# A change to a kernel

A Trainium2 kernel in raw Bass. Each change is traced through the code before it is run; then its result is given, and at the end why.

## The inputs

From the reference program:

~~~python
kernel_name = 'mk_cond_seq_d2_seqx_r4_4821d2'
~~~

The reference program's inputs, by name, type and shape:

~~~text
x: float32 [8, 512, 256]
cond_256: float32 [8, 64]
L0_cond_norm_w: float32 [256, 64]
L0_cond_up_w: float32 [2048, 256]
L0_cond_down_w: float32 [256, 1024]
L1_cond_attn_gamma_w: float32 [256, 64]
L1_cond_attn_beta_w: float32 [256, 64]
L1_cond_W_q: float32 [256, 256]
L1_cond_W_k: float32 [256, 256]
L1_cond_W_v: float32 [256, 256]
L1_cond_W_o: float32 [256, 256]
L1_cond_attn_alpha_w: float32 [256, 64]
L1_cond_ffn_gamma_w: float32 [256, 64]
L1_cond_ffn_beta_w: float32 [256, 64]
L1_cond_gate_w: float32 [1024, 256]
L1_cond_hidden_w: float32 [1024, 256]
L1_cond_out_w: float32 [256, 1024]
L1_cond_out_b: float32 [256]
L1_cond_ffn_alpha_w: float32 [256, 64]
~~~

## The kernel

This version passes the check below. Parts that the changes do not touch are left out, as marked.

~~~python
import concourse.bass as bass
from concourse import mybir
from contextlib import ExitStack
def cond_seq_kernel(nc, x_tok, xT, condT, vec_wT, up_wT, down_wT, wqT, wkT, wvT, woT, gate_wT, hidden_wT,
                    out_wT, out_b, out):
    f32 = mybir.dt.float32
    f32r = mybir.dt.float32r
    bf16 = mybir.dt.bfloat16
    ALU = mybir.AluOpType
    ACT = mybir.ActivationFunctionType
    AX = mybir.AxisListType
    P = 128
    B = condT.shape[1]
    C = condT.shape[0]
    D = vec_wT.shape[2]
    KD = D // P
    S = xT.shape[0] * P // B
    T = S // P
    FF = down_wT.shape[0]
    KF = FF // P
    NH = gate_wT.shape[1] // P
    HD = 16
    G = 4
    J = 4
    GP = G // 2
# ... lines 26 to 30 left out
    ROWS = 3 * HD
    SROWS = ROWS + 2
    ctx = ExitStack()
    with ctx:
        def sb(stack, name, shape, dt=f32, side="left"):
            return stack.enter_context(nc.sbuf_tensor(name, shape, dt, side=side))
        def sem(name):
            return ctx.enter_context(nc.semaphore(name))
# ... lines 39 to 43 left out
        single = [ctx.enter_context(nc.psum_tensor(f"bank{i}", [P, W], f32)) for i in range(6)]
        raw_pair = ctx.enter_context(nc.psum_tensor("raw_pair", [P, 2, W], f32))
        psum = [s[:] for s in single] + [raw_pair[:, half, :] for half in range(2)]
# ... lines 47 to 51 left out
        gate_w = [sb(ctx, f"gate_w{i}", [P, KD, NH * P], f32r) for i in range(2)]
        hidden_w = [sb(ctx, f"hidden_w{i}", [P, KD, NH * P], f32r) for i in range(2)]
        out_w = [sb(ctx, f"out_w{i}", [P, NH, D], f32r) for i in range(2)]
# ... lines 55 to 57 left out
        wo = [sb(ctx, f"wo{i}", [P, GP, D], f32r) for i in range(2)]
        x_in = sb(ctx, "x_in", [P, T, KD, P])
        xa_part = [sb(ctx, f"xa_part{i}", [P, KD, S], f32r) for i in range(2)]
# ... lines 61 to 69 left out
        o_st = sb(staged, "o_st", [P, GP, D], side="right")
        staged.close()
        q_stack = sb(ctx, "q_stack", [P, 2 * G, S], f32r, side="right")
        k_stack = sb(ctx, "k_stack", [P, 2 * G, S], f32r, side="right")
        split = sb(ctx, "split", [P, 8, S], f32r, side="right")
# ... lines 75 to 82 left out
        out_st = up_st[:, 1, :].rearrange("p (k n) -> p k n", k=NH)
# ... lines 84 to 101 left out
        alpha_stored = sem("alpha_stored")
        down_steps = sem("down_steps")
        mean_summed = sem("mean_summed")
        late = [(q_st, wq, wqT), (k_st, wk, wkT), (v_st, wv, wvT), (o_st, wo, woT),
# ... lines 106 to 117 left out
        up_val_done = sem("up_val_done")
        gelu_done = sem("gelu_done")
        h_done = sem("h_done")
# ... lines 121 to 126 left out
        x1_done = sem("x1_done")
# ... lines 128 to 135 left out
        CREDIT1 = {x_split: 1, x_scaled: 2, gelu_done: 2, h_done: 2, quantised: 1, down_done: 2, x1_done: 4, ms_done: 1, rstd_done: 2, ms2_done: 1,
# ... lines 137 to 140 left out
        ones_ready = sem("ones_ready")
# ... lines 142 to 148 left out
        pair_free = [sem("bank_a_free"), sem("bank_b_free")]
# ... lines 150 to 163 left out
        score_full = sem("score_full")
        exp_done = sem("exp_done")
# ... lines 166 to 187 left out
        CREDIT2 = {pair_free[0]: 1, pair_free[1]: 1, raw_read: 1, exp_done: 1, pv_done: 2, o_read: 1, on_low: 1,
                   shift_loaded: 1, prod_low: 1, q_in_low: 1, f_in_low: 2,
                   x2_done[0]: 1, x2_done[1]: 1, y_done: 2, y_stored[0]: 1, y_stored[1]: 1}
        def credited(s, value):
            return value + CREDIT1.get(s, CREDIT2.get(s, 0))
# ... lines 193 to 217 left out
        gate_bank = psum[0:2]
        val_bank = psum[2:4]
        down_bank = psum[5]
        xn_bank = psum[4]
        UP, TURN, DOWN, NORM, STORE = 1, 3, 3, 4, 5
        STEPS = B * T + STORE
        def load_tile(sp, n):
# ... lines 225 to 233 left out
            if live(n, 0):
                if n > T:
                    sp.wait_ge(x1_done, credited(x1_done, n - T))
                sp.dma_start(xt[:, n % (T + 1), :], x_tok[n // T, n % T * P:(n % T + 1) * P, :]) \
                    .then_inc(xt_loaded[n % (T + 1)], 16)
        def act_tile(act, n):
            def act_gelu(j):
# ... lines 241 to 243 left out
                act.wait_ge(h_done, credited(h_done, 2 * m + j - 1))
                nc.scalar.activation(gelu[:, j, :], gate_bank[j][:], ACT.Gelu, scale=rstd[:, m % 2:m % 2 + 1]) \
                    .then_inc(gelu_done, 1)
            if live(n, NORM):
                m = n - NORM
                act.wait_ge(x1_done, credited(x1_done, m + 1))
# ... lines 250 to 286 left out
        def pool_tile(pool, n):
            if live(n, 0):
                if n >= 2:
                    pool.wait_ge(up_val_done, 2 * n - 2)
# ... lines 291 to 293 left out
                pool.wait_ge(gelu_done, credited(gelu_done, 2 * n - 2))
                pool.wait_ge(h_done, credited(h_done, 2 * n - 2))
# ... lines 296 to 304 left out
        def pe_tile(pe, n):
# ... lines 306 to 316 left out
            def up_gate(j):
                up(j, 0, gate_bank, FF, gelu_done, up_gate_done)
            def up_value(j):
                up(j, 1, val_bank, 0, h_done, up_val_done)
# ... lines 321 to 326 left out
            if live(n, DOWN):
# ... lines 328 to 331 left out
                pe.wait_ge(x1_done, credited(x1_done, m))
# ... lines 333 to 346 left out
        def dve_tile(dve, n):
            if live(n, 0):
                dve.wait_ge(x_scaled, credited(x_scaled, n + 1))
                if n >= 2:
                    dve.wait_ge(up_val_done, 2 * n - 2)
# ... lines 352 to 355 left out
            def gate(j):
                m = n - UP
                dve.wait_ge(up_val_done, 2 * m + j + 1)
                dve.wait_ge(gelu_done, credited(gelu_done, 2 * m + j + 1))
                nc.vector.scalar_tensor_tensor(h[:, j * W:(j + 1) * W], val_bank[j][:],
                                               rstd[:, m % 2:m % 2 + 1], gelu[:, j, :], ALU.mult, ALU.mult) \
                    .then_inc(h_done, 1)
# ... lines 363 to 369 left out
            if live(n, DOWN):
# ... lines 371 to 377 left out
                nc.vector.scalar_tensor_tensor(x1t[:, m % T, :], down_bank[:, 0:D], dequant[:, m % 2:m % 2 + 1],
                                               xt[:, m % (T + 1), :], ALU.mult, ALU.add).then_inc(x1_done, 1)
# ... lines 380 to 384 left out
            if live(n, UP):
                m = n - UP
                gate(1)
                dve.wait_ge(h_done, credited(h_done, 2 * m + 2))
# ... lines 389 to 418 left out
        def store_alphas_sp(sp):
            sp.wait_ge(alpha_done, 3)
            sp.dma_start(alpha_dram, alpha_sb[:].rearrange("b a n -> b (a n)")).then_inc(alpha_stored, 16)
        def load_late_sp(sp, numbers):
            for n in numbers:
# ... lines 424 to 427 left out
                wo_rows = woT.rearrange("(g e j d) n -> e j d g n", g=GP, e=2, j=J)
                for j in range(J):
                    for e in range(2):
                        row = 32 * j + HD * e
                        sp.dma_start(o_st[row:row + HD, :, :], wo_rows[e, j]).then_inc(weight_loaded[n], 16)
# ... lines 433 to 481 left out
        def vector_pe(v, k):
            return nc.tensor.matmul(psum[7][:, (v * KD + k) * B:(v * KD + k + 1) * B],
# ... lines 484 to 489 left out
        def vectors_pe(pe):
# ... lines 491 to 496 left out
            for v in range(2):
                last = nc.tensor.matmul(psum[6][0:B, v * D:(v + 1) * D], cond_sb[:], vec_w[:, 5 + v, :],
                                        start=True, stop=True)
            last.then_inc(vectors_done, 1)
        def mean_pe(pe):
            pe.wait_ge(consts_ready, 4)
            pe.wait_ge(down_steps, 1)
            nc.tensor.matmul(psum[5][:, 0:1], ones[:], absum[:], start=True, stop=True).then_inc(mean_summed, 1)
        def vectors_view():
            return psum[7][:, 0:5 * KD * B].rearrange("p (v b) -> p b v", b=B)
# ... lines 507 to 514 left out
        def alphas_dve(dve):
            dve.wait_ge(vectors_done, 3)
            dve.wait_ge(small_loaded, 16 * 2)
            nc.vector.tensor_copy(alpha_sb[:, 0:2, :], psum[6][0:B, :].rearrange("b (a n) -> b a n", a=2)) \
# ... lines 519 to 531 left out
        def down_mean_dve(dve):
            dve.wait_ge(mean_summed, 1)
            nc.vector.tensor_scalar(mean[:], psum[5][:, 0:1], 1.0 / (FF * D), 1e-5, ALU.mult, ALU.max) \
# ... lines 535 to 546 left out
            dve.wait_ge(down_steps, 5)
            nc.vector.tensor_scalar(down_q[:], down_st[:], ROUND, None, ALU.subtract).then_inc(down_steps, 1)
        def phase1_program(eng, tile_step, before):
            for n in range(STEPS):
                before(eng, n)
                tile_step(eng, n)
        PIECES = [(n, part) for n in range(7) for part in range((1, 1, 1, 1, 4, 4, 4)[n])]
        def pieces_at(n):
            return [i for i in range(len(PIECES)) if n == (3 + i if i < 2 else 5 + (i - 2) // 2)]
# ... lines 556 to 562 stand in the diff
        def before_sp(sp, n):
            if n == 1:
                load_up_sp(sp)
            elif n == 2:
                load_down_sp(sp)
                load_late_sp(sp, (0, 1, 2, 3))
            elif n == 3:
                sp.wait_ge(up_low, len(CHUNKS))
                load_late_sp(sp, (4, 5))
            elif n == T + 2:
                sp.wait_ge(down_steps, 6)
                load_late_sp(sp, (6,))
            elif n == 2 * T:
                store_alphas_sp(sp)
            elif n == XA_AT:
                for s in range(2):
                    sp.wait_ge(xa_stored[s], credited(xa_stored[s], 2 * 16))
                load_xa_sp(sp, 0)
            elif n == XA_NEXT_AT:
                for s in range(2):
# ... lines 583 to 588 stand in the diff
                    sp.wait_ge(pair_free[w], credited(pair_free[w], 1))
                    stack_dma(sp, 0, w, half, r)
        def before_act(act, n):
            if n == 0:
                load_small_act(act)
            elif n == 1:
                for i in range(len(CHUNKS)):
                    up_high_act(act, i)
            for i in pieces_at(n):
                late_high_act(act, i)
            if n == SPLIT_AT:
                split_xa_act(act, 0)
            for w in range(2):
                if n == QK_AT[w] + 1:
# ... lines 603 to 610 stand in the diff
        def before_pool(pool, n):
            if n == 0:
                constants_pool(pool)
            for i in pieces_at(n - 1):
                late_low_pool(pool, i)
# ... lines 616 to 621 stand in the diff
        def before_pe(pe, n):
            if n == 0:
                scale_pe(pe)
            elif n == 4:
                vectors_pe(pe)
            for w in range(2):
                if n == QK_AT[w]:
                    pe.wait_ge(par_ready, 2)
                    pe.wait_ge(alpha_done, 3)
                    qk_pe(pe, 0, 0, w, 0, psum[6 + w])
                if n == HALF_AT:
# ... lines 633 to 648 stand in the diff
            elif n == 1:
                for i in range(len(CHUNKS)):
                    up_low_dve(dve, i)
            elif n == STORE:
                vectors_dve(dve)
                alphas_dve(dve)
            for w in range(2):
# ... lines 656 to 671 stand in the diff
        x1_in = sb(ctx, "x1_in", [P, T, D])
        xf_part = [sb(ctx, f"xf_part{i}", [P, KD, S], f32r) for i in range(2)]
        x2 = sb(ctx, "x2", [P, T, D])
        o_sb = sb(ctx, "o_sb", [P, S])
        o_tok = sb(ctx, "o_tok", [P, S])
        o_pair = sb(ctx, "o_pair", [P, S])
        inv_sum = sb(ctx, "inv_sum", [P, S // 32, 1])
        ss3 = sb(ctx, "ss3", [P, T])
        ms3 = sb(ctx, "ms3", [P, T])
# ... lines 681 to 683 left out
        score_bank = psum[0:3]
        ab = psum[3:5]
        o_bank = psum[5]
        SOFTMAX_SCALE = HD ** -0.5
# ... lines 688 to 690 left out
        HALVES = 2 * G * T
        SHIFTS = 8 * 16
        STACK = 12 * 16
        RESERVED = NH - 2
        def staging(m, w, early=False):
            if m == 0 or early:
                return split[:, 2 + w, :], split[:, 6 + w, :]
            return hid[0][:, RESERVED + w, :], hid[1][:, RESERVED + w, :]
        PROJECTION = [(a, m, k) for k in range(KD) for a, m in PARTS]
        def qk_pe(pe, c, m, w, use, bank=None):
            bank = ab[w] if bank is None else bank
            pe.wait_ge(q_in_low, credited(q_in_low, c + 1))
            pe.wait_ge(pair_free[w], credited(pair_free[w], use))
# ... lines 704 to 708 left out
        def qk_act(act, m, w, use, bank=None, early=False):
# ... lines 710 to 713 left out
        def qk_dve(dve, m, w, n, bank=None, early=False):
# ... lines 715 to 717 left out
            nc.vector.scalar_tensor_tensor(low, bank[:], SOFTMAX_SCALE if w == 0 else 1.0, high.bitcast(f32),
                                           ALU.mult, ALU.subtract).then_inc(pair_free[w], 1)
        def stack_dma(eng, m, w, half, r, early=False):
            part = ((0, 0, 1), (0, 1, 0))[w][r]
            eng.dma_start((q_stack, k_stack)[w][64 * half + r:64 * half + ROWS:ROWS // HD, G * m:G * m + G, :]
                          .bitcast(f32), staging(m, w, early)[part][64 * half:64 * half + 64, :].bitcast(f32)) \
                .then_inc(stacked[m], 16)
        def stack_sp(sp, m, uses, scores=None, all_rows=False, early=False):
            for w in range(2):
                sp.wait_ge(pair_free[w], credited(pair_free[w], uses[w] + 1))
                if scores is not None:
                    sp.wait_ge(score_full, scores)
                for r in range(ROWS // HD - (2 if w == 1 and not all_rows else 0)):
                    for half in range(2):
                        stack_dma(sp, m, w, half, r, early)
        def stack_act(act, m, half, use, scores=None):
            act.wait_ge(pair_free[1], credited(pair_free[1], use + 1))
            if scores is not None:
                act.wait_ge(score_full, scores)
            for r in range(ROWS // HD - 2, ROWS // HD):
                stack_dma(act, m, 1, half, r)
        def v_pe(pe, c, m, use):
            pe.wait_ge(q_in_low, credited(q_in_low, c + 1))
            pe.wait_ge(pair_free[m], credited(pair_free[m], use))
# ... lines 742 to 747 left out
        def v_act(act, c, m, use):
            act.wait_ge(pv_done, credited(pv_done, c * 16))
            act.wait_ge(pair_full[m], use + 1)
            nc.scalar.activation(v_ext[:, m * HALF:(m + 1) * HALF, :, 0:HD],
                                 ab[m][:].rearrange("p (t h d) -> p t h d", t=HALF, d=HD), ACT.Copy) \
                .then_inc(pair_free[m], 1)
# ... lines 754 to 797 left out
        def shift_dma(eng, g, part, i):
# ... lines 799 to 801 left out
            eng.dma_start(dst[:, :, :, i, :].bitcast(f32), shift_rows[first:first + J * T, :]) \
                .then_inc(shift_loaded, 16)
        def shift_sp(sp, b, g, blocks=P // 32):
            sp.wait_ge(shift_turned, b * G + (g + 1))
            for part in range(2):
                for i in range(blocks):
                    shift_dma(sp, g, part, i)
# ... lines 809 to 828 left out
        def values_pe(pe, b, g, kt, v_use=None):
            if v_use is not None:
                m = kt // HALF
                pe.wait_ge(pair_free[m], credited(pair_free[m], v_use[m] + 1))
# ... lines 833 to 835 left out
            for j in range(J):
                last = nc.tensor.matmul(o_bank[32 * j:32 * j + HD + 1, :], v_ext[:, kt, J * g + j, :],
# ... lines 838 to 843 left out
        def sums_dve(dve, b, g):
# ... lines 845 to 847 left out
            nc.vector.transpose(o_tok[:], o_bank[:]).then_inc(o_read, 1)
        def divide_dve(dve, b, g):
            blocks = o_tok[:].rearrange("p (q d) -> p q d", d=32)
            dve.wait_ge(o_read, credited(o_read, b * G + (g + 1)))
            nc.vector.reciprocal(inv_sum[:], blocks[:, :, HD:HD + 1]).then_inc(norm_steps, 1)
            dve.wait_ge(norm_steps, b * (2 * G) + (2 * g + 1))
            pairs = o_pair[:].rearrange("p (q e d) -> p q e d", e=2, d=HD)
            nc.vector.tensor_tensor(pairs[:, :, g % 2, :], blocks[:, :, 0:HD],
                                    inv_sum[:].broadcast_to([P, S // 32, HD]), ALU.mult).then_inc(norm_steps, 1)
        def turn_dve(dve, b, gp):
            dve.wait_ge(norm_steps, b * (2 * G) + (4 * gp + 4))
            dve.wait_ge(on_low, credited(on_low, b * GP + gp))
            nc.vector.transpose(o_sb[:], o_pair[:]).then_inc(on_done, 1)
        def normalise_act(act, b, gp, wo_use=None):
            act.wait_ge(on_done, b * GP + (gp + 1))
            if wo_use is not None:
                act.wait_ge(pair_free[1], credited(pair_free[1], wo_use + 1))
            nc.scalar.activation(split[:, gp, :], o_sb[:], ACT.Copy).then_inc(on_high, 1)
        def normalise_pool(pool, b, gp):
            pool.wait_ge(on_high, b * GP + (gp + 1))
# ... lines 868 to 875 left out
        def wo_pe(pe, c, t, use):
            m = t // HALF
            if t == 0:
                pe.wait_ge(on_low, credited(on_low, c * GP + GP))
            if t % HALF == 0:
                pe.wait_ge(pair_free[m], credited(pair_free[m], use))
            steps = [(a, wp, gp) for gp in range(GP) for a, wp in PARTS]
            for i, (a, wp, gp) in enumerate(steps):
                last = nc.tensor.matmul(ab[m][:, (t % HALF) * D:(t % HALF + 1) * D],
                                        split[:, 4 * a + gp, t * P:(t + 1) * P], wo[wp][:, gp, :],
# ... lines 886 to 888 left out
        def wo_dve(dve, c, m, use):
# ... lines 890 to 892 left out
            nc.vector.tensor_tensor(by_tiles(scratch[m]), bank_view(m),
                                    aalpha[:].unsqueeze(1).broadcast_to([P, HALF, D]), ALU.mult) \
                .then_inc(pair_free[m], 1)
        def x2_dve(dve, c, m, use, rows=None):
# ... lines 897 to 899 left out
            dve.wait_ge(pair_free[m], credited(pair_free[m], use + 1))
# ... lines 901 to 936 left out
        def xf_pe(pe, c, use, normed=None):
            pe.wait_ge(xn3_done, 2 * c + 2)
            for k in range(KD):
                pe.wait_ge(pair_free[k], credited(pair_free[k], use[k]))
# ... lines 941 to 946 left out
        def xf_dve(dve, c, use, splits):
# ... lines 948 to 950 left out
            nc.vector.tensor_scalar(x_in[:, :, 0, :], ab[0][:].rearrange("p (t n) -> p t n", t=T),
                                    affine[:, 0:1], affine[:, KD:KD + 1], ALU.mult, ALU.add).then_inc(pair_free[0], 1)
        def xf_act(act, c, use, splits):
# ... lines 954 to 960 left out
            nc.scalar.activation(x_in[:, :, 1, :], ab[1][:].rearrange("p (t n) -> p t n", t=T), ACT.Identity,
                                 bias=affine[:, KD + 1:KD + 2], scale=affine[:, 1:2]).then_inc(pair_free[1], 1)
        def xf_pool(pool, c, use, order):
            for k in order:
                pool.wait_ge(pair_free[k], credited(pair_free[k], use[k] + 1))
# ... lines 966 to 968 left out
        def work_bank(n, f, spare):
            return psum[n] if spare and f % 2 == 1 else ab[n]
        def hidden_pe(pe, c, n, f, use, spare=False):
            order = (0, 1) if spare else (1, 0)
            pe.wait_ge(f_in_high, KD * (c + 1))
            pe.wait_ge(pair_free[n], credited(pair_free[n], use + (max(f - 1, 0) if spare else f)))
# ... lines 975 to 981 left out
        def gate_act(act, c, f, use, spare=False):
            act.wait_ge(pair_full[0], use + (f + 1))
            if f > 0:
                act.wait_ge(pair_free[1], credited(pair_free[1], use + f))
            nc.scalar.activation(scratch[0][:], work_bank(0, f, spare)[:], ACT.Tanh, scale=0.5).then_inc(tanh_done, 1)
        def gate_dve(dve, c, f, spare=False):
            dve.wait_ge(tanh_done, c * NH + (f + 1))
            nc.vector.scalar_tensor_tensor(scratch[0][:], scratch[0][:], 1.0, work_bank(0, f, spare)[:], ALU.add, ALU.mult) \
                .then_inc(pair_free[0], 1)
        def product_dve(dve, c, f, use, spare=False):
            dve.wait_ge(pair_free[0], credited(pair_free[0], use + (f + 1)))
            dve.wait_ge(prod_low, credited(prod_low, c * NH + f))
            dve.wait_ge(pair_full[1], use + (f + 1))
            nc.vector.scalar_tensor_tensor(scratch[1][:], scratch[0][:], 0.5, work_bank(1, f, spare)[:], ALU.mult, ALU.mult) \
                .then_inc(pair_free[1], 1)
        def product_act(act, c, f, use, staged):
            if f == RESERVED:
                act.wait_ge(stacked[1], staged * STACK)
            act.wait_ge(pair_free[1], credited(pair_free[1], use + (f + 1)))
            nc.scalar.activation(hid[0][:, f, :], scratch[1][:], ACT.Copy).then_inc(prod_high, 1)
        def product_pool(pool, c, f):
            pool.wait_ge(prod_high, c * NH + (f + 1))
            nc.gpsimd.tensor_tensor(hid[1][:, f, :], scratch[1][:], hid[0][:, f, :].bitcast(f32), ALU.subtract) \
                .then_inc(prod_low, 1)
        def out_pe(pe, c, t, half, use):
            m = t // HALF
            if half == 0 and t % HALF == 0:
                pe.wait_ge(pair_free[m], credited(pair_free[m], use))
            pe.wait_ge(prod_low, credited(prod_low, c * NH + NH // 2 * (half + 1)))
            steps = [(a, wp, f) for f in range(NH) for a, wp in PARTS]
            n = len(steps) // 2
            for i in range(half * n, half * n + n):
                a, wp, f = steps[i]
                last = nc.tensor.matmul(ab[m][:, (t % HALF) * D:(t % HALF + 1) * D], hid[a][:, f, t * P:(t + 1) * P],
# ... lines 1016 to 1018 left out
        def out_dve(dve, c, m, use):
            dve.wait_ge(fscale_loaded, (c + 1) * 16)
            dve.wait_ge(prod_low, credited(prod_low, c * NH + NH))
            dve.wait_ge(pair_full[m], use + 1)
            nc.vector.tensor_tensor(by_tiles(scratch[m]), bank_view(m),
                                    fscale[:].unsqueeze(1).broadcast_to([P, HALF, D]), ALU.mult).then_inc(pair_free[m], 1)
        def out_pool(pool, c, m, use):
            pool.wait_ge(x2_biased, c + 1)
            pool.wait_ge(pair_free[m], credited(pair_free[m], use + 1))
# ... lines 1028 to 1033 stand in the diff
            return {"xf": 6, "ffn": 8, "out": 24} if following else {"xf": 7, "ffn": 9, "out": 25}
        def plan(ffn, following):
            table = [[] for _ in range(HALVES)]
            if ffn:
# ... lines 1038 to 1048 stand in the diff
                at_h = stages(following)
                table[at_h["xf"]] = [("xf",)]
                for f in range(NH):
                    table[at_h["ffn"] + 2 * f] = [("gate", f)]
                    table[at_h["ffn"] + 2 * f + 1] = [("hidden", f)]
                for n, pieces in enumerate(OUT_PIECES if following else OUT_PIECES[:LAST_PIECES]):
                    table[at_h["out"] + n] = [("out", t, half) for t, half in pieces]
            return table
        def uses(ffn, following):
            order = ["qk1"] * ffn + ["v"] + ["wo"] * ffn + ["qk0"] * (following > 0) + ["xf"] * ffn
            at = {stage: (n, n) for n, stage in enumerate(order)}
            n = len(order)
            at["hidden"] = n
            at["out"] = n + NH
            return at, (n + NH + 1 if ffn else n)
# ... lines 1064 to 1071 stand in the diff
            for i in range(FILL):
                nc.tensor.matmul(ab[1][:], wo[0][:, i % GP, 0:P], wo[1][:, 0:2, :].rearrange("p g n -> p (g n)"),
                                 start=(i == 0), stop=(i == FILL - 1))
        def fill_last_pe(pe, h, u, at):
            if h == LAST_FILLS[0]:
                pe.wait_ge(pair_free[0], credited(pair_free[0], u + at["wo"][0] + 1))
            for i in range(LAST_FILL):
                nc.tensor.matmul(ab[0][:], wo[0][:, i % GP, 0:P], wo[1][:, 0:2, :].rearrange("p g n -> p (g n)"),
                                 start=(i == 0), stop=(i == LAST_FILL - 1))
        def fill_pe(pe, h, u, at, count):
            if h == FILL_FIRST:
                pe.wait_ge(pair_free[0], credited(pair_free[0], u + at["v"][0] + 1))
            if h == FILL_NEXT:
                pe.wait_ge(pair_free[0], credited(pair_free[0], u + at["qk0"][0] + 1))
            for i in range(count):
                nc.tensor.matmul(ab[0][:], wo[0][:, i % GP, 0:P], wo[1][:, 0:2, :].rearrange("p g n -> p (g n)"),
                                 start=(i == 0), stop=(i == count - 1))
        BEFORE = 2
        USES_FIRST, USES_LOOP = uses(False, 2)[1], uses(True, 2)[1]
        def last_of(b, g):
            return (b, g - 1) if g > 0 else (b - 1, G - 1)
        def excursion_pe(pe, b, h, ffn, following):
            g, kt = h // 2 // T, h // 2 % T
            rb, rg, e = raw_at(b, h + AHEAD)
            raws = following or h + AHEAD < RAWS * G
            for x in range(2):
                score_pe(pe, b, g, kt, 2 * (h % 2) + x)
                if raws and ffn:
# ... lines 1100 to 1116 stand in the diff
                if not following and h in LAST_FILLS:
                    fill_last_pe(pe, h, u, at)
                for p in table[h]:
                    if p[0] == "qk":
                        qk_pe(pe, b if p[1] == 1 else b + 1, p[1], p[2], u + at[f"qk{p[1]}"][p[2]])
                    elif p[0] == "v":
                        v_pe(pe, b, p[1], u + at["v"][p[1]])
                    elif p[0] == "wo":
                        wo_pe(pe, b - 1, p[1], u + at["wo"][p[1] // HALF])
                    elif p[0] == "xf":
                        xf_pe(pe, b - 1, both(u, at["xf"]))
                    elif p[0] == "out":
# ... lines 1129 to 1137 stand in the diff
                    if p[0] == "gate":
                        gate_act(act, b - 1, p[1], u + at["hidden"])
                    elif p[0] == "qk" and p[1:] != (1, 0):
                        if not ffn and p[2] == 0:
                            act.wait_ge(stacked[1], STACK)
                        qk_act(act, p[1], p[2], u + at[f"qk{p[1]}"][p[2]])
                for x in range(2):
                    exp_act(act, b, g, kt, 2 * (h % 2) + x)
                for p in done:
                    if p[0] == "hidden":
                        product_act(act, b - 1, p[1], u + at["hidden"], b + 1)
                if ffn and h == 0:
# ... lines 1150 to 1158 stand in the diff
                for m in range(2):
                    if ffn and h == WO_AT + 1 + m:
                        squares_act(act, b - 1, m)
                if ffn and h == WO_AT + 3:
                    normed_act(act, b - 1)
                if ffn and h == at_h["xf"]:
                    xf_act(act, b - 1, both(u, at["xf"]), b + 2 if following else b + 1)
                if not ffn and h % RAWS == RAWS - 3:
# ... lines 1167 to 1175 stand in the diff
                    if p in (("qk", 1, 1), ("qk", 0, 1)):
                        qk_dve(dve, p[1], 1, 4 * b + (2 if p[1] == 1 else 4))
                    elif p[0] == "wo" and p[1] % HALF == HALF - 1:
                        wo_dve(dve, b - 1, p[1] // HALF, u + at["wo"][p[1] // HALF])
                        if p[1] == T - 1:
                            x2_dve(dve, b - 1, 1, u + at["wo"][1])
                    elif p[0] == "hidden":
                        product_dve(dve, b - 1, p[1], u + at["hidden"])
                    elif p[0] == "out" and p[1] % HALF == HALF - 1 and p[2] == 1:
# ... lines 1185 to 1188 left out
                if h < HALVES and (following or h + AHEAD < RAWS * G):
# ... lines 1190 to 1196 left out
                if ffn and h == WO_AT + 1:
                    x2_dve(dve, b - 1, 0, u + at["wo"][0])
                if ffn and h == WO_AT + 3:
                    normed_dve(dve, b - 1)
                if ffn and h == at_h["xf"] + 1:
                    xf_dve(dve, b - 1, both(u, at["xf"]), b + 2 if following else b + 1)
                for p in done:
                    if p[0] == "gate":
                        gate_dve(dve, b - 1, p[1])
                    elif p == ("qk", 0, 0):
                        qk_dve(dve, 0, 0, 4 * b + 4)
                if h < HALVES and h % 8 == 0 and (g > 0 or ffn):
                    sums_dve(dve, *last_of(b, g))
                if h == 0 and ffn:
                    divide_dve(dve, *last_of(b, g))
                if ffn and h == 0:
                    qk_dve(dve, 1, 0, 4 * b + 2)
                if h == 0 and ffn:
                    turn_dve(dve, b - 1, GP - 1)
                if h % 8 == 1 and g > 0:
# ... lines 1217 to 1223 stand in the diff
                done = table[h - 1] if h > 0 else []
                if ffn and h == 1:
# ... lines 1226 to 1232 stand in the diff
                if ffn and h == at_h["xf"]:
                    xf_pool(pool, b - 1, both(u, at["xf"]), (1, 0))
                    bias_pool(pool, b - 1)
                for p in done:
                    if p[0] == "hidden":
                        product_pool(pool, b - 1, p[1])
                    elif p[0] == "out" and p[1] % HALF == HALF - 1 and p[2] == 1:
                        out_pool(pool, b - 1, p[1] // HALF, u + at["out"])
        def sp_x1(sp, c):
            sp.dma_start(x1_in[:], x1_dram[c].rearrange("t p n -> p t n")).then_inc(x1_loaded, 16)
            sp.dma_start(aalpha[:], alpha_dram[c, 0:D].partition_broadcast(P)).then_inc(aalpha_loaded, 16)
        def sp_fbias(sp, c):
            sp.dma_start(fbias[:], alpha_dram[c, 2 * D:3 * D].partition_broadcast(P)).then_inc(fbias_loaded, 16)
        def sp_fscale(sp, c):
            sp.wait_ge(y_done, credited(y_done, 2 * c))
            sp.dma_start(fscale[:], alpha_dram[c, D:2 * D].partition_broadcast(P)).then_inc(fscale_loaded, 16)
        def sp_store(sp, c):
            for m in range(2):
# ... lines 1251 to 1257 stand in the diff
            blocks = P // 32 if ffn else P // 64
            shift_sp(sp, b, 1, blocks)
            if ffn:
                sp.wait_ge(f_in_low, credited(f_in_low, b * KD))
            sp_x1(sp, b)
            if following > 1:
                sp.wait_ge(q_in_low, credited(q_in_low, b + 2))
                load_xa_sp(sp, b + 2)
            if ffn:
                sp.wait_ge(x2_biased, b)
            sp_fbias(sp, b)
            shift_sp(sp, b, 2, blocks)
            if following:
                stack_sp(sp, 0, both(u, at["qk0"]), b * 64 + 32)
            if ffn:
                sp_fscale(sp, b - 1)
            shift_sp(sp, b, 3, blocks)
            if following:
                shift_sp(sp, b + 1, 0, blocks)
            if ffn:
                sp_store(sp, b - 1)
        END = BEFORE + USES_FIRST + (B - 2) * USES_LOOP + uses(True, 0)[1]
        LAST_OUT = BEFORE + USES_FIRST + (B - 2) * USES_LOOP + uses(True, 0)[0]["out"]
# ... lines 1281 to 1288 stand in the diff
            for t in range(T):
                sp.wait_ge(x1_stored[t], credited(x1_stored[t], B * 16))
        def sp_after(sp):
            sp_fscale(sp, B - 1)
            for t in range(T):
                sp.wait_ge(out_added, t + 1)
                sp.dma_start(out[B - 1, t * P:(t + 1) * P, :], x1_in[:, t, :]).then_inc(out_stored, 16)
            for m in range(2):
# ... lines 1297 to 1300 left out
        def act_after(act):
            normalise_act(act, B - 1, GP - 1)
            for m in range(2):
                squares_act(act, B - 1, m, x1_in)
            normed_act(act, B - 1, x1_in, last_normed_rows)
            xf_act(act, B - 1, (END + 1, END + 1), B)
            for f in range(NH):
                gate_act(act, B - 1, f, END + 2, True)
# ... lines 1309 to 1316 stand in the diff
            rstd_pool(pool, B - 1)
            xf_pool(pool, B - 1, (END + 1, END + 1), (0, 1))
            bias_pool(pool, B - 1, x1_in)
            for f in range(NH):
# ... lines 1321 to 1330 stand in the diff
                                 start=(i == 0), stop=(i == count - 1))
        def last_out_pe(pe, t, half):
            pe.wait_ge(prod_low, credited(prod_low, (B - 1) * NH + NH // 2 * (half + 1)))
            steps = [(a, wp, f) for f in range(NH) for a, wp in PARTS]
            n = len(steps) // 2
            for i in range(half * n, half * n + n):
                a, wp, f = steps[i]
                last = nc.tensor.matmul(LAST_BANKS[t][:, 0:D], hid[a][:, f, t * P:(t + 1) * P], out_w[wp][:, f, :],
# ... lines 1339 to 1341 left out
        def pe_after(pe):
# ... lines 1343 to 1348 left out
            fill_last(pe, 10)
            xf_pe(pe, B - 1, (END + 1, END + 1), last_normed_rows)
            fill_last(pe, 12)
            for f in range(NH):
                for n in range(2):
                    hidden_pe(pe, B - 1, n, f, END + 2, True)
            for half in range(2):
                for t in range(T):
# ... lines 1357 to 1364 stand in the diff
            scaled = (o_tok, o_pair)[t % 2][:, 0:D]
            nc.vector.tensor_tensor(scaled, LAST_BANKS[t][:, 0:D], fscale[:], ALU.mult).then_inc(out_scaled, 1)
            dve.wait_ge(x2_biased, B)
            dve.wait_ge(out_scaled, t + 1)
            nc.vector.tensor_tensor(x1_in[:, t, :], x1_in[:, t, :], scaled, ALU.add).then_inc(out_added, 1)
        def dve_after(dve):
            normalise_dve(dve, B - 1, G - 1)
            out_dve(dve, B - 2, 1, LAST_OUT)
# ... lines 1373 to 1375 left out
            affine_dve(dve, B - 1)
            mean_dve(dve, B - 1)
            normed_dve(dve, B - 1, x1_in, last_normed_rows)
            xf_dve(dve, B - 1, (END + 1, END + 1), B)
            for f in range(NH):
                gate_dve(dve, B - 1, f, True)
                product_dve(dve, B - 1, f, END + 2, True)
            for t in range(T):
# ... lines 1384 to 1390 stand in the diff
                batch(eng, B - 2 + n, BEFORE + USES_FIRST + (B - 3 + n) * USES_LOOP, True, 1 - n)
            after(eng)
        with nc.Block() as block:
            @block.sync
            def _(sp):
                phase2_program(sp, sp_before, sp_batch, sp_after)
            @block.scalar
            def _(act):
                phase2_program(act, act_before, act_batch, act_after)
            @block.gpsimd
            def _(pool):
                phase2_program(pool, pool_before, pool_batch, pool_after)
            @block.tensor
            def _(pe):
                phase2_program(pe, pe_before, pe_batch, pe_after)
            @block.vector
            def _(dve):
                phase2_program(dve, dve_before, dve_batch, dve_after)
# ... lines 1409 to 1439 left out
~~~

## The check

Each version is built for the chip and then run in the instruction-level simulator with its race detector on. The run must end, and the outputs must be finite and agree with the reference within bounds. A version can fail by a data race, a semaphore race, a deadlock, NaN or inf, wrong values, a read of memory that it has not written, or a refusal by the build. The simulator fills memory that was never written with NaN and refuses most reads of bytes that still belong to an earlier tile. The race detector takes semaphore waits and drains, with what follows from them, as order. Queue order serves between TensorE's matmuls and transposes, except in the row-tile case below; on another engine it does not order a compute instruction's write after an earlier compute instruction's read, whatever the distance. It also counts as data races, when nothing orders them, two engines on one PSUM bank and 32-partition quadrant, reads included; two matmuls from different row tiles of one tiling mode into one bank and quadrant; and two Pool instructions in which different Q7 cores both read or both write the same 16 partitions, the cores being counted from each operand's start partition. A wait on an engine's compute instruction covers its earlier compute instructions. Most reads of SBUF or PSUM bytes last written under another tensor's name are refused, padding included.

## Change 1, to the kernel above

~~~diff
--- before.py
+++ after.py
@@ -556,7 +556,7 @@
         XA_AT, SPLIT_AT, ONES_AT, QK_AT, STACK_AT = 11, 13, (15, 16), (16, 17), 19
         RAWS_AT, XA_NEXT_AT = 23, 17
         HALF_AT, HALF_BANK = B * T + DOWN - 1, (psum[3], psum[2])
-        DRAIN_FILL = 6
+        EARLY, SHIFT_AT = 3, B * T
         def raws_before(n):
             return (n - RAWS_AT,) if 0 <= n - RAWS_AT < AHEAD else ()
         STACK_SP = [(0, half, r) for half in range(2) for r in range(ROWS // HD)] + [(1, half, 0) for half in range(2)]
@@ -583,6 +583,9 @@
                     sp.wait_ge(xa_stored[s], credited(xa_stored[s], 4 * 16))
                 sp.wait_ge(q_in_low, credited(q_in_low, 1))
                 load_xa_sp(sp, 1)
+            elif n == SHIFT_AT:
+                sp.wait_ge(alpha_stored, 16)
+                shift_sp(sp, 0, 0)
             elif 0 <= n - STACK_AT < 4:
                 sp.wait_ge(stack_ones, 2)
                 for w, half, r in STACK_SP[2 * (n - STACK_AT):2 * (n - STACK_AT) + 2]:
@@ -603,8 +606,12 @@
                     act.wait_ge(alpha_stored, 16)
                     qk_act(act, 0, w, 0, psum[6 + w])
                 if n == HALF_AT + w:
+                    if w == 0:
+                        act_batch(act, 0, BEFORE, False, 2, (0,))
                     act.wait_ge(stacked[0], STACK)
                     qk_act(act, 1, w, 1, HALF_BANK[w], True)
+            if HALF_AT < n < HALF_AT + EARLY:
+                act_batch(act, 0, BEFORE, False, 2, (n - HALF_AT,))
             if n in (STACK_AT, STACK_AT + 1):
                 act.wait_ge(stack_ones, 2)
                 stack_act(act, 0, n - STACK_AT, 0)
@@ -616,6 +623,9 @@
             for k in range(KD):
                 if n == SPLIT_AT + 1 + k:
                     split_first_pool(pool, k)
+            if n == HALF_AT:
+                pool.wait_ge(up_val_done, 2 * B * T)
+                nc.gpsimd.memset(v_ext[:, :, :, HD:HD + 1], 1.0).then_inc(ones_ready, 1)
             for half in range(2):
                 if n == ONES_AT[half]:
                     nc.gpsimd.memset(k_stack[:, G * half:G * (half + 1), :].bitcast(f32), 1.0).then_inc(stack_ones, 1)
@@ -633,16 +643,15 @@
                     if w == 0:
                         pe.wait_ge(gelu_done, credited(gelu_done, 2 * B * T))
                         pe.wait_ge(h_done, credited(h_done, 2 * B * T))
+                        pe_batch(pe, 0, BEFORE, False, 2, (0,))
                     qk_pe(pe, 0, 1, w, 1, HALF_BANK[w])
-            if n > HALF_AT:
-                drain_fill_pe(pe)
+            if HALF_AT < n < HALF_AT + EARLY:
+                if n == HALF_AT + 1:
+                    pe.wait_ge(pair_free[1], credited(pair_free[1], 2))
+                pe_batch(pe, 0, BEFORE, False, 2, (n - HALF_AT,))
             for e in raws_before(n):
                 for half in (1, 0):
                     raw_pe(pe, *raw_at(0, e), half)
-        def drain_fill_pe(pe):
-            for i in range(DRAIN_FILL):
-                nc.tensor.matmul(psum[0][:], wo[0][:, i % GP, 0:P], wo[1][:, 0:2, :].rearrange("p g n -> p (g n)"),
-                                 start=(i == 0), stop=(i == DRAIN_FILL - 1))
         def before_dve(dve, n):
             if n == 0:
                 scale_dve(dve)
@@ -656,16 +665,22 @@
                 if n == QK_AT[w] + 1:
                     qk_dve(dve, 0, w, 0, psum[6 + w])
                 if n == HALF_AT + w:
+                    if w == 0:
+                        dve_batch(dve, 0, BEFORE, False, 2, (0,))
                     qk_dve(dve, 1, w, 2, HALF_BANK[w], True)
+            if HALF_AT < n < HALF_AT + EARLY:
+                if n == HALF_AT + 1:
+                    nc.vector.memset(o_bank[:], 0.0)
+                dve_batch(dve, 0, BEFORE, False, 2, (n - HALF_AT,))
             for e in raws_before(n):
                 b, g, r = raw_at(0, e)
                 maximum_dve(dve, b, g, r)
                 if r == RAWS - 1:
                     shift_dve(dve, b, g)
         phase1.close()
-        hid = [sb(ctx, f"hid{i}", [P, NH, S], f32r) for i in range(2)]
         v_ext = sb(ctx, "v_ext", [P, T, G * J, HD + 1])
         probs = sb(ctx, "probs", [P, 2 * J, S])
+        hid = [sb(ctx, f"hid{i}", [P, NH, S], f32r) for i in range(2)]
         aalpha = sb(ctx, "aalpha", [P, D])
         fscale = sb(ctx, "fscale", [P, D])
         fbias = sb(ctx, "fbias", [P, D])
@@ -1028,6 +1043,7 @@
             nc.gpsimd.tensor_tensor(halves(x2, m), halves(x2, m), by_tiles(scratch[m]), ALU.add).then_inc(y_done, 1)
         WO_AT = 2
         QK0_AT, TO_STACK = (4, 5), 16
+        V_FIRST, QK0_FIRST = (1, 3), (7, 9)
         OUT_PIECES = ([(0, 0)], [(2, 0)], [(0, 1)], [(1, 0)], [(1, 1)], [(2, 1)], [(3, 0)], [(3, 1)])
         LAST_PIECES = 5
         def stages(following):
@@ -1038,11 +1054,11 @@
                 table[0] = [("qk", 1, 0), ("qk", 1, 1)]
                 table[1] = [("v", 0), ("v", 1)]
             else:
-                table[0] = [("v", 0)]
-                table[1] = [("v", 1)]
+                for m in range(2):
+                    table[V_FIRST[m]] = [("v", m)]
             if following:
                 for w in range(2):
-                    table[QK0_AT[w]] = [("qk", 0, w)]
+                    table[(QK0_AT if ffn else QK0_FIRST)[w]] = [("qk", 0, w)]
             if ffn:
                 table[WO_AT] = [("wo", 0), ("wo", 1)]
                 table[WO_AT + 1] = [("wo", 2), ("wo", 3)]
@@ -1064,8 +1080,8 @@
         def both(u, stage):
             return tuple(u + n for n in stage)
         FILL = 3
-        LONG_FILLS = {6: 2, 20: 7}
-        FILL_FIRST, FILL_NEXT = 3, QK0_AT[1] + 1
+        LONG_FILLS = {20: 7}
+        FILL_FIRST, FILL_NEXT = V_FIRST[1] + 2, QK0_FIRST[1] + 2
         LAST_FILLS, LAST_FILL = (4, 5, 6), 2
         def fill_behind_pe(pe, u, at):
             pe.wait_ge(pair_free[1], credited(pair_free[1], u + at["xf"][1] + 1))
@@ -1100,17 +1116,22 @@
                     raw_pe(pe, rb, rg, e, 1 - x)
                 elif raws:
                     raw_half_pe(pe, rb, rg, e, 1 - x, h)
-        def pe_batch(pe, b, u, ffn, following):
+        def pe_batch(pe, b, u, ffn, following, hs=None):
             table, at = plan(ffn, following), uses(ffn, following)[0]
-            for h in range(HALVES):
+            for h in hs or range(HALVES):
+                if h == HALVES:
+                    break
                 excursion_pe(pe, b, h, ffn, following)
-                if not ffn and h == 1:
+                if not ffn and h == 2:
+                    pe.wait_ge(x1_done, credited(x1_done, B * T))
+                    pe.wait_ge(ones_ready, 1)
+                if not ffn and h == V_FIRST[1]:
                     pe.wait_ge(xa_done, credited(xa_done, B * T))
                 n = h // 2
                 if h % 2 == 0 and (n > 0 or ffn):
                     pb, pg = last_of(b, n // T) if n % T == 0 else (b, n // T)
                     values_pe(pe, pb, pg, (n - 1) % T, both(u, at["v"]) if n in (1, 1 + HALF) else None)
-                if not ffn and not table[h] and (h % 2 == 1 or h in LONG_FILLS):
+                if not ffn and h >= EARLY and not table[h] and (h % 2 == 1 or h in LONG_FILLS):
                     fill_pe(pe, h, u, at, LONG_FILLS.get(h, FILL))
                 if ffn and following and h == stages(following)["xf"] + 1:
                     fill_behind_pe(pe, u, at)
@@ -1129,9 +1150,9 @@
                         out_pe(pe, b - 1, p[1], p[2], u + at["out"])
                     else:
                         hidden_pe(pe, b - 1, 0 if p[0] == "gate" else 1, p[1], u + at["hidden"])
-        def act_batch(act, b, u, ffn, following):
+        def act_batch(act, b, u, ffn, following, hs=None):
             table, at, at_h = plan(ffn, following), uses(ffn, following)[0], stages(following)
-            for h in range(HALVES):
+            for h in hs or range(HALVES):
                 g, kt = h // 2 // T, h // 2 % T
                 done = table[h - 1] if h > 0 else []
                 for p in done:
@@ -1150,9 +1171,10 @@
                     qk_act(act, 1, 0, u + at["qk1"][0])
                 if ffn and h == 1:
                     normalise_act(act, b - 1, GP - 1)
-                if h in (1, 2):
-                    v_act(act, b, h - 1, u + at["v"][h - 1])
-                if following and h == 2:
+                for m in range(2):
+                    if h == (1 + m if ffn else V_FIRST[m] + 1):
+                        v_act(act, b, m, u + at["v"][m])
+                if following and h == (2 if ffn else V_FIRST[1] + 1):
                     split_xa_act(act, b + 1)
                 if g == 2 and h % 8 == 2:
                     normalise_act(act, b, 0, u + at["wo"][1] if ffn else None)
@@ -1167,9 +1189,9 @@
                     shift_act(act, *raw_at(b, h - 1 + AHEAD)[:2])
                 if following and h in (TO_STACK, TO_STACK + 1):
                     stack_act(act, 0, h - TO_STACK, u + at["qk0"][1], b * 64 + 32)
-        def dve_batch(dve, b, u, ffn, following):
+        def dve_batch(dve, b, u, ffn, following, hs=None):
             table, at, at_h = plan(ffn, following), uses(ffn, following)[0], stages(following)
-            for h in range(HALVES + 1):
+            for h in hs or range(HALVES + 1):
                 g = h // 2 // T
                 done = table[h - 1] if h > 0 else []
                 for p in done:
@@ -1217,7 +1239,7 @@
                     divide_dve(dve, b, g - 1)
                 if h % 8 == 2 and g == 2:
                     turn_dve(dve, b, 0)
-        def pool_batch(pool, b, u, ffn, following):
+        def pool_batch(pool, b, u, ffn, following, hs=None):
             table, at, at_h = plan(ffn, following), uses(ffn, following)[0], stages(following)
             for h in range(HALVES + 1):
                 g = h // 2 // T
@@ -1226,7 +1248,7 @@
                     normalise_pool(pool, b - 1, GP - 1)
                 if g == 2 and h % 8 == 2:
                     normalise_pool(pool, b, 0)
-                if following and h == 2:
+                if following and h == (2 if ffn else V_FIRST[1] + 1):
                     split_xa_pool(pool, b + 1)
                 if ffn and h == WO_AT + 3:
                     rstd_pool(pool, b - 1)
@@ -1251,7 +1273,7 @@
                 sp.wait_ge(y_done, credited(y_done, 2 * c + (m + 1)))
                 sp.dma_start(out[c, m * HALF * P:(m + 1) * HALF * P, :].rearrange("(t p) n -> p t n", p=P),
                              halves(x2, m)).then_inc(y_stored[m], 16)
-        def sp_batch(sp, b, u, ffn, following):
+        def sp_batch(sp, b, u, ffn, following, hs=None):
             at = uses(ffn, following)[0]
             if ffn:
                 stack_sp(sp, 1, both(u, at["qk1"]), all_rows=True)
@@ -1281,8 +1303,6 @@
         LAST_BANKS = (psum[2], psum[5], psum[6], psum[7])
         def sp_before(sp):
             phase1_program(sp, load_tile, before_sp)
-            sp.wait_ge(alpha_stored, 16)
-            shift_sp(sp, 0, 0)
             stack_sp(sp, 1, (1, 1), all_rows=True, early=True)
             for s in range(2):
                 sp.wait_ge(xa_stored[s], credited(xa_stored[s], B * T // 2 * 16))
@@ -1309,8 +1329,6 @@
                 product_act(act, B - 1, f, END + 2, B)
         def pool_before(pool):
             phase1_program(pool, pool_tile, before_pool)
-            pool.wait_ge(x1_done, credited(x1_done, B * T))
-            nc.gpsimd.memset(v_ext[:, :, :, HD:HD + 1], 1.0).then_inc(ones_ready, 1)
         def pool_after(pool):
             normalise_pool(pool, B - 1, GP - 1)
             out_pool(pool, B - 2, 1, LAST_OUT)
@@ -1321,10 +1339,6 @@
                 product_pool(pool, B - 1, f)
         def pe_before(pe):
             phase1_program(pe, pe_tile, before_pe)
-            pe.wait_ge(gelu_done, credited(gelu_done, 2 * B * T))
-            pe.wait_ge(h_done, credited(h_done, 2 * B * T))
-            pe.wait_ge(pair_free[1], credited(pair_free[1], 2))
-            pe.wait_ge(x1_done, credited(x1_done, B * T))
         def fill_last(pe, count):
             for i in range(count):
                 nc.tensor.matmul(psum[2][:], wo[0][:, i % GP, 0:P], wo[1][:].rearrange("p g n -> p (g n)"),
@@ -1357,8 +1371,6 @@
                     last_out_pe(pe, t, half)
         def dve_before(dve):
             phase1_program(dve, dve_tile, before_dve)
-            nc.vector.memset(o_bank[:], 0.0)
-            dve.wait_ge(ones_ready, 1)
         def last_out_dve(dve, t):
             dve.wait_ge(fscale_loaded, B * 16)
             dve.wait_ge(out_full, t + 1)
@@ -1384,7 +1396,7 @@
                 last_out_dve(dve, t)
         def phase2_program(eng, before, batch, after):
             before(eng)
-            batch(eng, 0, BEFORE, False, 2)
+            batch(eng, 0, BEFORE, False, 2, range(EARLY, HALVES + 1))
             with eng.Fori(0, B - 3) as i:
                 batch(eng, i + 1, i * USES_LOOP + (BEFORE + USES_FIRST), True, 2)
             for n in range(2):
~~~

### Trace

1. Hunks in order.
 - Constants: `DRAIN_FILL` goes; `EARLY, SHIFT_AT = 3, B * T` arrive.
 - SP: `shift_sp(sp, 0, 0)` moves from behind `phase1_program` in `sp_before` to `n == SHIFT_AT`.
 - ACT, PE, DVE: `h` = 0, 1, 2 of batch 0 move into phase 1 at `HALF_AT`, `HALF_AT + 1`, `HALF_AT + 2`.
 - Pool: the ones memset of `v_ext` moves to `HALF_AT`, behind `up_val_done`.
 - PE: the drain fillers go. DVE: the `o_bank` memset moves to `HALF_AT + 1`.
 - SBUF: `hid` is allocated after `v_ext` and `probs`.
 - Plan: `V_FIRST` = (1, 3), `QK0_FIRST` = (7, 9); fills are renumbered.
 - The batch functions gain `hs`; `phase2_program` passes `range(EARLY, HALVES + 1)` for batch 0.
 - The end-of-phase waits leave `pe_before`, `dve_before` and `pool_before`.

2. Constants. `HALF_AT = B * T + DOWN - 1` = B·T + 2, and `STEPS` = B·T + 5, so the last n is B·T + 4 = `HALF_AT + 2`. The early steps are therefore h = 0, 1, 2, each executed once. The tuples `(0,)` and `(n - HALF_AT,)` are non-empty, so `hs or ...` selects them.

3. SP shift at n = B·T. Can SP block there while others need it? It waits on `alpha_stored`, posted at n = 2·T on the same queue, and on `shift_turned` ≥ 1. The latter comes from the raws that start at n = 23. Whether every g = 0 raw precedes this point depends on `AHEAD`, whose line is left out, and B. No cycle shows in the printed lines. The shift target's address is also left out.

4. Score banks. `score_bank = psum[0:3]`, and `psum[0:2]` is `gate_bank`. Before h = 0 PE waits `gelu_done` and `h_done` up to 2·B·T, so gate and value banks have been consumed. `psum[2]` is `HALF_BANK[1]`; PE fills it at `HALF_AT`, after h = 0. Before h = 1 it waits `pair_free[1]` ≥ 2, and DVE's `qk_dve` for w = 1 increments that at `HALF_AT + 1`, before DVE's own h = 1. This closes.

5. V projection. m = 0 at h = 1 uses `ab[0]` = `psum[3]`, which is `HALF_BANK[0]`. `v_pe` waits `pair_free[0]` at `BEFORE` = 2, which needs both w = 0 uses freed. m = 1 at h = 3 uses `psum[4]` = `xn_bank`; PE waits `xa_done` at `V_FIRST[1]`. `v_act` runs at h = 2 and h = 4. `values_pe` at h = 2 waits `pair_free[0]` ≥ 3 and `ones_ready`, and both are produced without needing that step. At h = 10, kt = 0 is handled with n = 5, whose index 4 % T selects as before; the V half m = 1 is waited at n = 1 + `HALF`, i.e. h = 6 for `HALF` = 2, after `v_act` at h = 4.

6. `o_bank` memset. `psum[5]` is `down_bank`; DVE reads it in the last x1 instruction at tile n = `HALF_AT`, and the memset is issued at `HALF_AT + 1`. Does anything order this write after that read? Queue order does not on DVE. The printed waits before it are those of `qk_dve`, behind ACT work which has waited x1 only for m = B·T − 2 (`x1_done` ≥ B·T − 1). A wait could stand in lines 380 to 384 or 715 to 717, left out, so this stays an open risk. On PE's side, `x1_done` ≥ B·T is waited at h = 2 before `values_pe`.

7. SBUF reorder. `v_ext` and `probs` now take addresses from phase 1's released region. The Pool memset waits all `up_val_done`; probs follow scores, which follow the up matmuls on PE. Which phase 1 names lie there is left out.

8. Loop ranges for batch 0. `HALVES = 2 * G * T`; the stack wait `b * 64 + 32` shows 64 scores per batch, two per h, so `HALVES` = 32. The main call passes `range(3, 33)` to every engine.
 - DVE formerly ran `range(HALVES + 1)`, so 3..32 plus 0..2 is the same set.
 - PE formerly ran `range(HALVES)`; the added `if h == HALVES: break` removes h = 32.
 - Pool and SP ignore `hs` and run whole, as before.
 - ACT formerly ran `range(HALVES)`. Its new loop is `for h in hs or range(HALVES):` followed directly by `g, kt = h // 2 // T, h // 2 % T` and `done = table[h - 1] if h > 0 else []`. Is there a break?

9. The ACT body. Numbering from the hunk, `for p in done:` is old line 1137 and the printed body runs unbroken from 1138 to 1149: the `gate`/`qk` branches, then `for x in range(2): exp_act(act, b, g, kt, 2 * (h % 2) + x)`. No break or guard stands between. At h = 32, `table[31]` is a legal index, g = 4, kt = 0, and ACT emits `exp_act(act, 0, 4, 0, 0)` and `exp_act(act, 0, 4, 0, 1)`. G is 4, so this group does not exist in batch 0. The body of `exp_act` is left out, but a linear count puts these two at indices 64 and 65, which are batch 1's first two scores.

10. Consequence. PE does supply scores 64 and 65 at batch 1, h = 0, so the two extra exps can be satisfied rather than hang. Batch 1's ACT then issues its own exps of 64 and 65 at h = 0. If each exp increments `exp_done`, as the name and `CREDIT2` suggest, the count is 66 after the extras, and 68 after batch 1's h = 0, when only two of the four probs of kt = 0 exist. A `values_pe` waiting for four exps is let through by then, while ACT is still writing the other two: a PE read and an ACT write of `probs` with no order.

11. The score banks suffer likewise. After the extras, PE believes scores 64 and 65 are consumed and may refill their banks, three in rotation, while ACT's second exp of the same score still reads. TensorE and ScalarE then meet on one bank and quadrant, a collision in the Trainium skill's PSUM page. The surplus of two never shrinks, so every later batch is two ahead. Surplus increments only let `wait_ge` pass early, so a hang is less likely. Values would also be wrong, but the detector meets the unordered accesses first.

12. Other ACT branches at h = 32: `v_act` at 2 and 4, `stack_act` at 16 and 17, and normalisation at g = 2 do not fire. The surplus is exactly the two exps.

13. Ranking. The certain fault is ACT's extra h = `HALVES` step, which leaves `exp_done` two ahead from batch 1 on; the `o_bank` memset is a possible earlier fault of the same class. The forecast is a data race, with a hang or wrong values as lesser alternatives should `exp_act`'s unseen waits differ.

Verdict before the run: it fails with a data race (chance of passing: 6 in 100).

### Result

The version failed with a data race.

~~~text
PsumBankConflict: PSUM bank conflict (core 0): Activation READ(bank1) and the earlier PE WRITE(bank1) both use PSUM bank 1, partitions 0-31, and nothing orders them: the earlier instruction is PE instruction #1417 and engine Activation is only synchronized with PE instructions through #1415.
Prior Instruction I-5274 :  PE Matmult wait:S[exp_done]>=R[PE_tmp_5254] out=[dt.float32@bank1_set:[[512, 128], [1, 512]]] in=[dt.float32r@q_stack_set+262144:[[4096, 50], [1, 512]], dt.float32r@k_stack_set+262144:[[4096, 50], [1, 128]]] start_tensor_calc=True stop_tensor_calc=True tile_size=(64, 128) tile_position=(64, 0)  update:S[score_full]++1
Current Instruction I-1797 : ACT Activation wait:S[score_full]>=65 out=[dt.float32@probs_set:[[4096, 128], [1, 512]]] in=[dt.float32@bank1_set:[[512, 128], [1, 512]], 0, 1, 0] func=ActivationFunctionType.Exp  update:S[exp_done]++1
~~~

## Trying a fix

Step 9 found this: the ACT line's literal `score_full` >= 65 is its surplus `exp_act(act, 0, 4, 0, 0)`, reading bank1. PE's #1417 carries a register wait, so it is likely batch 1's second score, beyond the #1415 covered. ACT needs PE's guard at `HALVES`.

~~~diff
--- before.py
+++ after.py
@@ -1154,4 +1154,6 @@
             table, at, at_h = plan(ffn, following), uses(ffn, following)[0], stages(following)
             for h in hs or range(HALVES):
+                if h == HALVES:
+                    break
                 g, kt = h // 2 // T, h // 2 % T
                 done = table[h - 1] if h > 0 else []
~~~

ACT's batch 0 then covers h = 0 to 31, as before the change, so `exp_done` stays level with the scores. DVE and Pool keep their own `HALVES + 1` steps. No space or count is added. The remaining risk is a fault hidden later, in batch 1 or in the moved `hid`; the early `o_bank` memset likely ran before the reported instruction without complaint. A pass is likely. Chance of passing: 88 in 100.

The patched version passed the check.

The pass confirms that ACT's step at `HALVES` was the whole of what the check refused; the patched version was not run on a chip. The guard cures the fault: it adds no wait, moves nothing and gives up no part of the change. It does not prove which PE score #1417 was. The reading as batch 1's second score, like the forecast's view of when the `o_bank` memset ran, guesses at left-out lines.

## Why change 1 failed

The deciding rule is the check's: two engines on one PSUM bank and 32-partition quadrant need an order, reads included. A wait for a count covers only the instructions up to the one that supplies it, so a read placed there by a surplus step has no claim on its bank against later matmuls. Before the change, ACT's own `range(HALVES)` kept that step out. The Trainium skill's PSUM page says that a TensorE write against a ScalarE read raises `PSUM_COLLISION` and can give wrong data, so a chip is harmed when the two overlap.

The trace in hindsight. Steps 8 and 9 decided it: ACT's missing break is what the patched version adds. Step 9's linear count of the scores agrees with the printed wait.

Step 11 names the right class of fault by another mechanism than the one reported: "TensorE and ScalarE then meet" after PE "may refill their banks" against "ACT's second exp of the same score". The surplus might allow that later, but the run stopped at the first extra exp itself. The `probs` race of step 10 is not what was reported.

Step 12's "exactly the two exps" passes over `h % RAWS == RAWS - 3`, whose `RAWS` is not printed. The `o_bank` memset of step 6 stands unchanged in the patched version, so the check accepts it; the lines that order it are not printed.

To carry over. When one explicit range replaces each engine's own loop bound, compare the old bound of every engine with the new one and run the last index through each body that lacks a guard.
